# A change to a kernel

A Trainium2 kernel in Tile. Each change is traced through the code before it is run; then its result is given, and at the end why.

## The inputs

The reference program's inputs, by name, type and shape:

~~~text
x: float32 [8, 512, 256]
ctx_1024: float32 [8, 64, 256]
mask_BxSxS2_ik1: int32 [8, 512, 64]
L0_attn_W_q: float32 [256, 256]
L0_attn_W_k: float32 [256, 256]
L0_attn_W_v: float32 [256, 256]
L0_attn_W_o: float32 [256, 256]
L0_attn_W_down_kv: float32 [256, 64]
L0_attn_W_up_k: float32 [64, 256]
L0_attn_W_up_v: float32 [64, 256]
L0_ffn_W_exp: float32 [256, 1024]
L0_ffn_b_exp: float32 [1024]
L0_ffn_up_weights: float32 [10, 512, 2, 2]
L0_ffn_up_bias: float32 [1024]
L0_ffn_down_weights: float32 [10, 512, 2, 2]
L0_ffn_W_con: float32 [1024, 256]
L0_ffn_b_con: float32 [256]
L0_ffn_down_bias: float32 [256]
L1_attn_wq: float32 [1024, 256]
L1_attn_w_kv_down: float32 [128, 256]
L1_attn_w_k_up: float32 [1024, 128]
L1_attn_w_v_up: float32 [1024, 128]
L1_attn_wo: float32 [256, 1024]
L1_xattn_Wq1: float32 [256, 512]
L1_xattn_Wk1: float32 [256, 512]
L1_xattn_Wv1: float32 [256, 512]
L1_xattn_Wk2: float32 [256, 512]
L1_xattn_Wv2: float32 [256, 512]
L1_xattn_Wo: float32 [512, 256]
L1_xattn_bo: float32 [256]
L1_ffn_gamma: float32 [256]
L1_ffn_beta: float32 [256]
L1_ffn_router_w: float32 [8, 256]
L1_ffn_W1: float32 [8, 256, 1024]
L1_ffn_W2: float32 [8, 1024, 256]
~~~

## The kernel

This version passes the check below. Parts that the changes do not touch are left out, as marked.

~~~python
from contextlib import ExitStack, contextmanager
from functools import partial
import numpy as np
import concourse.bass as bass
import concourse.tile as tile
from concourse import mybir
from concourse._compat import with_exitstack
from concourse.masks import make_identity
F32 = mybir.dt.float32
I32 = mybir.dt.int32
AF = mybir.ActivationFunctionType
ALU = mybir.AluOpType
AX = mybir.AxisListType
PSUM = bass.MemoryType.PSUM
P = 128
S = 512
D = 256
S2 = 64
NT = S // P
KC = D // P
NEG = -1.0e30
LN_EPS = 1e-5
SLOT = 2048
BLK = 256
def _pipeline(units, stages, later=None):
    units = list(units)
    for step in range(len(units) + len(stages) - 1):
        for k, stage in enumerate(stages):
            if 0 <= step - k < len(units):
                stage(*units[step - k])
        if later:
            later.pop(0)()
    while later:
        later.pop(0)()
@with_exitstack
def decoder_kernel(ctx: ExitStack, tc: tile.TileContext, a: dict, out: bass.AP):
    nc = tc.nc
    NB = a["x"].shape[0]
    NE = a["mo_w1"].shape[0]
    REGION = NB * S
    NBLK = 2 * REGION // BLK + NE - 1
    ROW = D + NE + 1
    pe, act, dve, pool, sp = nc.tensor, nc.scalar, nc.vector, nc.gpsimd, nc.sync
    const = ctx.enter_context(tc.tile_pool(name="const", bufs=1))
    ring = ctx.enter_context(tc.tile_pool(name="ring", bufs=8))
    work = ctx.enter_context(tc.tile_pool(name="work", bufs=2))
    pp = {}
    @contextmanager
    def psum(name, s, t, o):
        with (
            tc.tile_pool(name=f"ps_s{name}", bufs=s, space=PSUM) as pp["s"],
            tc.tile_pool(name=f"ps_t{name}", bufs=t, space=PSUM) as pp["t"],
            tc.tile_pool(name=f"ps_o{name}", bufs=o, space=PSUM) as pp["o"],
        ):
            yield
    def phase(name):
        return tc.tile_pool(name=name, bufs=2, side="right", reuse_waits="tile")
    def slot(name):
        return ring.tile([P, SLOT], F32, tag="slot", name=name)
    def s_tile(name):
        return pp["s"].tile([P, 2, 512], F32, tag="s", name=name)
    def t_tile(name):
        return pp["t"].tile([P, 4, P], F32, tag="t", name=name)
    def o_tile(name):
        return pp["o"].tile([P, 512], F32, tag="o", name=name)
    n_evac = [0]
    def evac(dst, src):
        n_evac[0] += 1
        if n_evac[0] % 2:
            dve.tensor_copy(dst, src)
        else:
            act.copy(dst, src)
    ident = const.tile([P, P], F32, name="ident")
    make_identity(nc, ident)
    mhalf = const.tile([P, NT], F32, name="mhalf")
    pool.memset(mhalf, -0.5)
    one = const.tile([1, 1], F32, name="one")
    pool.memset(one, 1.0)
    row16 = const.tile([P, 4], F32, name="row16")
    pool.memset(row16, 0.0)
    pool.affine_select(
        out=row16, in_=row16, compare_op=ALU.not_equal, fill=1.0, base=-16, pattern=[[-32, 4]], channel_multiplier=1
    )
    aug = const.tile([P, 1], F32, name="aug")
    dve.tensor_reduce(aug, row16, AX.X, ALU.add)
    noaug = const.tile([P, 1], F32, name="noaug")
    dve.tensor_scalar(noaug, aug, -1.0, 1.0, ALU.mult, ALU.add)
    xs = [const.tile([P, NT, D], F32, name=f"x{b}") for b in range(NB)]
    def load_x(b):
        sp.dma_start(out=xs[b], in_=a["x"][b].rearrange("(i p) d -> p i d", p=P))
    load_x(0)
    def rows(w):
        return w.rearrange("(c p) n -> p c n", p=P)
    w0 = slot("w0")
    wkT = w0[:, 0:512].rearrange("p (c n) -> p c n", c=KC)
    wvT = w0[:, 512:1024].rearrange("p (c n) -> p c n", c=KC)
# ... lines 97 to 99 left out
    wupv = w0[0:64, 1792:2048]
    w1 = slot("w1")
    wq0 = w1[:, 0:1024].rearrange("p (c n) -> p c n", c=KC)
    fall, rise = w1[:, 1024:1536], w1[:, 1536:2048]
    wo0 = const.tile([P, KC, D], F32, name="wo0")
    decay = slot("decay").rearrange("p (i n) -> p i n", i=NT)
    sp.dma_start(out=wkT, in_=rows(a["l0_wkT"]))
    sp.dma_start(out=wvT, in_=rows(a["l0_wvT"]))
    sp.dma_start(out=wdown, in_=rows(a["l0_wdown"]))
    sp.dma_start(out=wq0, in_=rows(a["l0_wq"]))
    sp.dma_start(out=wupk, in_=a["l0_wupk"])
    sp.dma_start(out=wupv, in_=a["l0_wupv"])
    sp.dma_start(out=fall, in_=a["decay"][0].partition_broadcast(P))
    sp.dma_start(out=rise, in_=a["decay"][S - 1].partition_broadcast(P))
    dve.tensor_scalar(rise, rise, float(np.exp(0.01 * (S - 1))), None, ALU.mult)
    for t in (fall, rise):
        dve.tensor_scalar(t, t, noaug, aug, ALU.mult, ALU.add)
    sp.dma_start(out=decay, in_=a["decay"].rearrange("(i p) n -> p i n", p=P))
    sp.dma_start(out=wo0, in_=rows(a["l0_wo"]))
    for b in range(1, NB):
        load_x(b)
    wup = slot("wup").rearrange("p (c n) -> p c n", c=KC)
    wdnT = slot("wdnT").rearrange("p (c n) -> p c n", c=KC)
    sp.dma_start(out=wup, in_=rows(a["ff_wexp"]))
    sp.dma_start(out=wdnT, in_=rows(a["ff_wconT"]))
    upb = const.tile([P, 8], F32, name="upb")
    sp.dma_start(out=upb, in_=a["ff_upb"].rearrange("(c p) -> p c", p=P))
    dnb = const.tile([P, D], F32, name="dnb")
    dnb2 = work.tile([P, D], F32, tag="r", name="dnb2", bufs=1)
    sp.dma_start(out=dnb, in_=a["ff_bcon"].partition_broadcast(P))
    sp.dma_start(out=dnb2, in_=a["ff_dbias"].partition_broadcast(P))
    pool.tensor_tensor(dnb, dnb, dnb2, ALU.add)
    bo1 = const.tile([P, D], F32, name="bo1")
    sp.dma_start(out=bo1, in_=a["xa_bo"].partition_broadcast(P))
    ctxT = const.tile([P, KC, NB * S2], F32, name="ctxT")
    sp.dma_start(out=ctxT, in_=rows(a["ctxT"]))
    small = const.tile([P, 16], F32, name="small")
    sp.dma_start(out=small, in_=a["small"])
    hmask, rev = small[:, 0:8], small[:, 8:16]
    def transposed(dst, src, width=D):
        for c in range(width // P):
            t = t_tile("tT")
            for i in range(NT):
                pe.transpose(t[:, i, :], src[:, i, c * P : (c + 1) * P], ident)
            evac(dst[:, c, :], t.rearrange("p i n -> p (i n)"))
    def x_transposed(b):
        xT = work.tile([P, KC, S], F32, tag="xT", name="xT")
        transposed(xT, xs[b])
        return xT
    def normed(dst, r, on_act=False):
        st = work.tile([P, NT, 6], F32, tag="st", name="st")
        mv = work.tile([P, NT, 2], F32, tag="mv", name="mv")
        ve = work.tile([P, NT], F32, tag="ve", name="ve")
        rs = work.tile([P, NT], F32, tag="rs", name="rs")
        for i in range(NT):
            dve.bn_stats(st[:, i, :], r[:, i, :])
            dve.bn_aggr(mv[:, i, :], st[:, i, :])
        dve.tensor_scalar(ve, mv[:, :, 1], LN_EPS, None, ALU.add)
        pool.tensor_tensor(rs, ve, mhalf, ALU.pow)
        if on_act:
            dve.scalar_tensor_tensor(ve, mv[:, :, 0], -1.0, rs, ALU.mult, ALU.mult)
        for i in range(NT):
            if on_act:
                act.activation(dst[:, i, :], r[:, i, :], AF.Identity, bias=ve[:, i : i + 1], scale=rs[:, i : i + 1])
                continue
            dve.tensor_scalar(
                dst[:, i, :], r[:, i, :], mv[:, i, 0:1], rs[:, i : i + 1], ALU.subtract, ALU.mult
            )
    def r_tile():
        return work.tile([P, NT, D], F32, tag="r", name="r", bufs=1)
    def project_and_norm(b, lhs, w, n, plus, later=None):
        r = r_tile()
        def piece(i2):
            o = o_tile("o_out").rearrange("p (i n) -> p i n", i=2)
            for j in range(2):
                i = 2 * i2 + j
                for c in range(n):
                    pe.matmul(
                        o[:, j, :],
                        lhsT=lhs[:, c, i * P : (i + 1) * P],
                        rhs=w[:, c, :],
                        start=(c == 0),
                        stop=(c == n - 1),
                    )
            dve.tensor_tensor(r[:, 2 * i2 : 2 * i2 + 2, :], o, plus[:, 2 * i2 : 2 * i2 + 2, :], ALU.add)
            if i2 == NT // 2 - 1:
                normed(xs[b], r)
        for i2 in range(NT // 2):
            if later is None:
                piece(i2)
            else:
                later.append(partial(piece, i2))
    def p_tile(n=S, bufs=3):
        return ph.tile([P, 2, n], F32, tag="p", name="p", bufs=bufs)
    def pt_tile():
        return ph.tile([P, 2, NT, P], F32, tag="pt", name="pt")
    def col(name, n):
        return work.tile([P, n], F32, tag=name, name=name, bufs=4)
    def masked_softmax(s, p, m, n, scale, add_or_mult, sums, at):
        mx = col("mx", 2)
        nm = col("nm", 2)
        op, reduced = add_or_mult
        for j in range(2):
            dve.tensor_tensor_reduce(
                out=p[:, j, 0:n],
                in0=s[:, j, 0:n],
                in1=m,
                scale=1.0,
                scalar=-3.0e38,
                op0=op,
                op1=reduced,
                accum_out=mx[:, j : j + 1],
            )
        dve.tensor_scalar(nm, mx, -scale, None, ALU.mult)
        for j in range(2):
            act.activation(
                p[:, j, 0:n], p[:, j, 0:n], AF.Exp,
                bias=nm[:, j : j + 1], scale=scale, accum_out=sums[:, at + j : at + j + 1],
            )
    def probs_transposed(p, pt, n):
        for j in range(2):
            t = t_tile("tP")
            for k in range(n):
                pe.transpose(t[:, k, :], p[:, j, k * P : (k + 1) * P], ident)
            evac(pt[:, j, 0:n, :], t[:, 0:n, :])
    def butterfly_ops(bfly, bias_row, ahead=4):
        def in_turn(*operands):
            tc.keep_in_program_order(pool.tensor_tensor(*operands))
        def coef(name, k, at, rows_):
            w = bfly.tile([P, 512], F32, tag="coef", name="coef", bufs=ahead + 1)
            sp.dma_start(out=w[0:rows_], in_=a[name][k, at].partition_broadcast(rows_))
            return w
        def stage(name, k, ys, cross):
            stride = 2**k
            nb = 512 // stride
            to_a, to_b = cross
            for y, rows_, n in ys:
                v = y.rearrange("p c (k two s) -> p c k two s", two=2, s=stride)
                va, vb = [[v[:, c, :, j, :] for c in range(n)] for j in range(2)]
                def temp(name):
                    t = bfly.tile([P, KC, 512], F32, tag=name, name=name, bufs=1)
                    return [t[0:rows_, c].rearrange("p (k s) -> p k s", s=stride) for c in range(n)]
                def scaled_by(dst, src, w, rows_=rows_):
                    in_turn(dst, src, w[0:rows_].rearrange("p (k s) -> p k s", s=stride), ALU.mult)
                t1, t2 = temp("bt1"), temp("bt2")
                for at, dst, src in ((to_a, t1, vb), (to_b, t2, va), (0, va, va), (3, vb, vb)):
                    for c in range(n):
                        yield partial(coef, name, k, at, rows_) if c == 0 else None, partial(scaled_by, dst[c], src[c]), True
                    if at in (0, 3):
                        for c in range(n):
                            yield None, partial(in_turn, src[c], src[c], (t1 if at == 0 else t2)[c], ALU.add), False
        def stages():
            row = bias_row.unsqueeze(1)
            for k in range(10):
                yield from stage("ff_upw", k, ((wup, P, KC), (row, 1, 1)), (1, 2))
            for k in reversed(range(10)):
                yield from stage("ff_dnw", k, ((wdnT, P, KC),), (2, 1))
        waiting, coefs, last = [], 0, None
        for fetch, run, mult in stages():
            waiting.append((fetch and fetch(), run, mult))
            coefs += fetch is not None
            while coefs == ahead:
                w, run, mult = waiting.pop(0)
                if w is not None:
                    last, coefs = w, coefs - 1
                run(*([last] if mult else []))
                yield
        for w, run, mult in waiting:
            last = w if w is not None else last
            run(*([last] if mult else []))
            yield
    live = {}
    def qk_tiles():
        q = ph.tile([P, S], F32, tag="q", name="q")
        k = ph.tile([P, S], F32, tag="k", name="k")
        return q, k
    def l0_prepare(b):
        def turn(c):
            if c == 0:
                live["xT", b] = work.tile([P, KC, S], F32, tag="xT", name="xT")
            t = t_tile("tT")
            for i in range(NT):
                pe.transpose(t[:, i, :], xs[b][:, i, c * P : (c + 1) * P], ident)
            act.copy(live["xT", b][:, c, :], t.rearrange("p i n -> p (i n)"))
        def latent():
            xT = live["xT", b]
            latT = work.tile([P, S], F32, tag="lat", name="lat")
            o = t_tile("o_lat").rearrange("p i n -> p (i n)")
            for k in range(KC):
                pe.matmul(o[0:64, :], lhsT=wlat[:, k, :], rhs=xT[:, k, :], start=(k == 0), stop=(k == KC - 1))
            act.copy(latT[0:64, :], o[0:64, :])
            live["lat", b] = latT
        def values():
            latT = live["lat", b]
            v = vaug[b % 2]
            s = s_tile("s_v")
            for t in range(NT):
                pe.matmul(
                    s[:, t // 2, (t % 2) * D : (t % 2 + 1) * D],
                    lhsT=latT[0:64, t * P : (t + 1) * P],
                    rhs=wupv,
                    start=True,
                    stop=True,
                )
            act.copy(
                v[:, :, 0:272].rearrange("p i (h n) -> p i h n", n=17)[:, :, :, 0:16],
                s.rearrange("p j (i h n) -> p (j i) h n", i=2, n=16),
            )
            live["att", b] = work.tile([P, NT, D], F32, tag="att", name="att")
        return [partial(turn, 0), partial(turn, 1), latent, values]
    def l0_project(b, g):
        xT, latT = live["xT", b], live["lat", b]
        q, k = qk_tiles()
        s = s_tile("s_qk")
        for c in range(KC):
            pe.matmul(s[:, 0, :], lhsT=wq0[:, c, g * P : (g + 1) * P], rhs=xT[:, c, :], start=(c == 0), stop=(c == KC - 1))
        pe.matmul(s[:, 1, :], lhsT=wupk[:, g * P : (g + 1) * P], rhs=latT[0:64, :], start=True, stop=True)
        act.copy(q, s[:, 0, :])
        act.activation(k, s[:, 1, :], AF.Identity, bias=aug)
        live["qk", b, g] = q, k
        live["mx", b, g] = col("mx", 16).rearrange("p (i j) -> p i j", i=NT)
        live["diag", b, g] = diags[g % 2]
    def l0_maxima(b, g, i):
        q, k = live["qk", b, g]
        mx = live["mx", b, g]
        for pair in range(2):
            s = s_tile("s_sc")
            for j in range(2):
                h = 32 * (2 * pair + j)
                pe.matmul(
                    s[:, j, :], lhsT=q[h : h + 32, i * P : (i + 1) * P], rhs=k[h : h + 32, :], start=True, stop=True
                )
            for j in range(2):
# ... lines 333 to 349 left out
    def l0_shift(b, g):
# ... lines 351 to 360 left out
        for name, x, tab in (("kr", k, rise), ("kf", k, fall), ("qf", q, fall), ("qr", q, rise)):
            t = ph.tile([P, S], F32, tag=name, name=name)
# ... lines 363 to 365 left out
    def l0_probs(b, g, kt):
# ... lines 367 to 380 left out
        for s in s2:
            pt = ph.tile([P, 2, S], F32, tag="pt", name="pt", bufs=3)
# ... lines 383 to 385 left out
    def l0_values(b, g, kt):
        pts = live.pop(("pt", b, g, kt))
        if kt == 0:
            live["o", b, g] = o_tile("o_pv")
        v, o = vaug[b % 2], live["o", b, g]
        for h in range(4):
            n = (4 * g + h) * 17
            pe.matmul(
                o[32 * h : 32 * h + 32, :],
                lhsT=v[:, kt, n : n + 32],
                rhs=pts[h // 2][:, h % 2, :],
                start=(kt == 0),
                stop=(kt == NT - 1),
            )
        if kt == NT - 1:
            oT = ph.tile([P, S], F32, tag="oT", name="oT", bufs=1)
            act.copy(oT, live.pop(("o", b, g)))
            live["oT", b, g] = oT
            del live["st", b, g], live["diag", b, g]
    def l0_finish(b, g):
        oT, att = live.pop(("oT", b, g)), live["att", b]
        t = t_tile("tO")
        for i in range(NT):
            pe.transpose(t[:, i, :], oT[:, i * P : (i + 1) * P], ident)
        t = t.rearrange("p i (h n) -> p i h n", n=32)
        rsum = col("rsum", 16).rearrange("p (i h) -> p i h", i=NT)
        dve.reciprocal(rsum, t[:, :, :, 16])
        dve.tensor_tensor(
            att[:, :, g * 64 : (g + 1) * 64].rearrange("p i (h n) -> p i h n", h=4),
            t[:, :, :, 0:16],
            rsum.unsqueeze(3).to_broadcast([P, NT, 4, 16]),
            ALU.mult,
        )
    def l0_output(b):
        aT = ph.tile([P, KC, S], F32, tag="aT", name="aT", bufs=1)
        r = r_tile()
        def turn(c):
            t = t_tile("tT")
            for i in range(NT):
                pe.transpose(t[:, i, :], live["att", b][:, i, c * P : (c + 1) * P], ident)
            act.copy(aT[:, c, :], t.rearrange("p i n -> p (i n)"))
        def product(i2):
            o = t_tile("o_out").rearrange("p (j i) n -> p j (i n)", j=2)
            for j in range(2):
                i = 2 * i2 + j
                for c in range(KC):
                    pe.matmul(
                        o[:, j, :], lhsT=aT[:, c, i * P : (i + 1) * P], rhs=wo0[:, c, :], start=(c == 0), stop=(c == KC - 1)
                    )
            dve.tensor_tensor(r[:, 2 * i2 : 2 * i2 + 2, :], o, xs[b][:, 2 * i2 : 2 * i2 + 2, :], ALU.add)
            if i2 == 1:
                normed(xs[b], r, on_act=True)
        return [partial(turn, 0), partial(turn, 1), partial(product, 0), partial(product, 1)]
    with tc.tile_pool(name="bfly", bufs=1, side="right") as bfly, phase("l0_self") as ph, psum("a", 3, 1, 1):
        vaug = [ph.tile([P, NT, 288], F32, name=f"vaug{n}", bufs=1) for n in range(2)]
        mneg = ph.tile([P, NT, P], F32, name="mneg", bufs=1)
        pool.memset(mneg, 0.0)
        for n in range(2):
            pool.memset(vaug[n], 1.0)
        scored = slot("scored").rearrange("p (h n) -> p h n", h=4)
        diags = [slot(f"diag{i}").rearrange("p (i h n) -> p i h n", i=NT, h=4) for i in range(2)]
        dve.tensor_tensor(wkT, wkT, wvT, ALU.add)
        o = o_tile("o_wlat")
        for c in range(KC):
            for k in range(KC):
                pe.matmul(
                    o[:, c * 64 : (c + 1) * 64],
                    lhsT=wkT[:, k, c * P : (c + 1) * P],
                    rhs=wdown[:, k, :],
                    start=(k == 0),
                    stop=(k == KC - 1),
                )
        dve.tensor_copy(wlat.rearrange("p c n -> p (c n)"), o[:, 0 : KC * 64])
        bias_row = bfly.tile([1, 1024], F32, name="bias_row")
        sp.dma_start(out=bias_row, in_=a["ff_bexp"].rearrange("(o n) -> o n", o=1))
        butterfly = butterfly_ops(bfly, bias_row)
        units = [(b, g) for b in range(NB) for g in range(4)]
        later = []
        for piece in l0_prepare(0):
            piece()
        for u in units[:2]:
            l0_project(*u)
        for u in units[:2]:
            for i in range(NT):
                l0_maxima(*u, i)
            if u == units[0]:
                l0_shift(*u)
        l0_project(*units[2])
        for n, (b, g) in enumerate(units):
            ahead2 = units[n + 2] if n + 2 < len(units) else None
            if g == 0 and b + 1 < NB:
                later.extend(l0_prepare(b + 1))
            for kt in range(NT):
                l0_probs(b, g, kt)
                if kt:
                    l0_values(b, g, kt - 1)
                elif n:
                    l0_values(*units[n - 1], NT - 1)
                if ahead2:
                    l0_maxima(*ahead2, kt)
                if kt == 1 and n + 1 < len(units):
                    l0_shift(*units[n + 1])
                if kt == 2 and n:
                    l0_finish(*units[n - 1])
                    if g == 0:
                        later.extend(l0_output(b - 1))
                if later:
                    later.pop(0)()
                for _ in range(3 - kt % 2):
                    next(butterfly, None)
                if kt == NT - 1 and n + 3 < len(units):
                    l0_project(*units[n + 3])
        l0_values(*units[-1], NT - 1)
        l0_finish(*units[-1])
        later.extend(l0_output(NB - 1))
        for piece in later:
            piece()
        for _ in butterfly:
            pass
        o = o_tile("o_bias")
        for f in range(8):
            pe.matmul(o[:, f : f + 1], lhsT=bias_row[0:1, f * P : (f + 1) * P], rhs=one, start=True, stop=True)
        dve.tensor_tensor(upb, o[:, 0:8], upb, ALU.add)
    ctx.enter_context(psum("b", 2, 2, 2))
    wqT = slot("wqT").rearrange("p (c n) -> p c n", c=KC)
    turned = slot("turned").rearrange("p (two j n) -> p two j n", two=2, j=2)
    kd_ku = slot("kd_ku")
    wkdT = kd_ku[:, 0:256].rearrange("p (c n) -> p c n", c=KC)
    wkuT = kd_ku[:, 256:1280]
    wvuT = slot("vu")[:, 0:1024]
    woT1 = slot("woT1").rearrange("p (c n) -> p c n", c=8)
    tabs = slot("tabs")
    cs = tabs[:, 0:1024].rearrange("p (t n) -> p t n", t=2)
    causal = tabs[:, 1024:1536]
    sp.dma_start(out=wqT, in_=rows(a["at_wqT"]))
    sp.dma_start(out=wkdT, in_=rows(a["at_wkdT"]))
    sp.dma_start(out=wkuT, in_=a["at_wkuT"])
    sp.dma_start(out=wvuT, in_=a["at_wvuT"])
    sp.dma_start(out=cs[:, 0, :], in_=a["rope"][0])
    for h in range(0, P, 32):
        sp.dma_start(out=cs[h : h + 32, 1, :], in_=a["rope"][1][h ^ 32 : (h ^ 32) + 32, :])
    sp.dma_start(out=causal, in_=a["causal"])
    sp.dma_start(out=woT1, in_=rows(a["at_woT"]))
    def l0x_pre(b, i):
        if i:
            return
        xT = x_transposed(b)
        bd = work.tile([P, KC, 8, S2], F32, tag="att", name="bd")
        for c in range(KC):
            pool.tensor_tensor(
                bd[:, c],
                ctxT[:, c, b * S2 : (b + 1) * S2].unsqueeze(1).to_broadcast([P, 8, S2]),
                hmask.unsqueeze(2).to_broadcast([P, 8, S2]),
                ALU.mult,
            )
        mi = ph.tile([P, NT, S2], I32, tag="mi", name="mi")
        sp.dma_start(out=mi, in_=a["mask"][b].rearrange("(i p) k -> p i k", p=P))
        bias = ph.tile([P, NT, S2], F32, tag="bias", name="bias")
        dve.tensor_scalar(bias, mi, 1.0, 1.0e9, ALU.subtract, ALU.mult)
        v2 = ph.tile([P, 8, 32], F32, tag="v2", name="v2")
        pool.memset(v2, 0.0)
        for j in range(2):
            sp.dma_start(
                out=v2[64 * j : 64 * (j + 1), :, 16 * j : 16 * (j + 1)],
                in_=a["ctx"][b * S2 : (b + 1) * S2, :].rearrange("k (h two n) -> k h two n", two=2, n=16)[:, :, j, :],
            )
        live["xT", b], live["bd", b], live["bias", b], live["v2", b] = xT, bd, bias, v2
    def l0x_scores(b, i):
        xT, bd, bias = live["xT", b], live["bd", b], live["bias", b]
        s = s_tile("s_xs")
        for c in range(KC):
            pe.matmul(
                s[:, c, :],
                lhsT=xT[:, c, i * P : (i + 1) * P],
                rhs=bd[:, c].rearrange("p h k -> p (h k)"),
                start=True,
                stop=True,
            )
        p = p_tile().rearrange("p j n -> p (j n)")[:, 0:1024].rearrange("p (h k) -> p h k", h=16)
        mx, sums = col("mx16", 16), col("sums16", 16)
# ... lines 566 to 578 left out
    def l0x_transposes(b, i):
        p, sums = live.pop(("p", b, i))
        pf = p.rearrange("p h k -> p (h k)")
        pt = pt_tile().rearrange("p j k n -> p (j k) n")
        for c in range(2):
            t = t_tile("tP")
            for h in range(4):
                pe.transpose(t[:, h, :], pf[:, (4 * c + h) * P : (4 * c + h + 1) * P], ident)
            evac(pt[:, 4 * c : 4 * c + 4, :], t)
        live["pt", b, i] = pt, sums
    def l0x_values(b, i):
        pt, sums = live.pop(("pt", b, i))
        v2 = live["v2", b]
        o = o_tile("o_xpv")
        for h in range(8):
            pe.matmul(o[:, h * 32 : (h + 1) * 32], lhsT=pt[:, h, :], rhs=v2[:, h, :], start=True, stop=True)
        rsum = col("rsum16", 16)
        dve.reciprocal(rsum, sums)
# ... lines 597 to 599 left out
        dve.tensor_tensor(
            r[:, i, :].rearrange("p (h n) -> p h n", h=16),
            o[:, 0:D].rearrange("p (h n) -> p h n", h=16),
            rsum.unsqueeze(2).to_broadcast([P, 16, 16]),
            ALU.mult,
        )
        pool.tensor_tensor(r[:, i, :], r[:, i, :], xs[b][:, i, :], ALU.add)
        if i == NT - 1:
            normed(xs[b], r)
# ... lines 609 to 612 left out
    def big_tile(name, bufs=1):
        return ph.tile([P, 8, S], F32, tag="big", name=name, bufs=bufs)
    def ffn_up(b):
        xT = x_transposed(b)
        g = big_tile("g", 2)
        for f2 in range(4):
            s = s_tile("s_h")
            for j in range(2):
                f = 2 * f2 + j
                for c in range(KC):
                    pe.matmul(
                        s[:, j, :],
                        lhsT=wup[:, c, f * P : (f + 1) * P],
                        rhs=xT[:, c, :],
                        start=(c == 0),
                        stop=(c == KC - 1),
                    )
            for j in range(2):
                f = 2 * f2 + j
                act.activation(g[:, f, :], s[:, j, :], AF.Gelu, bias=upb[:, f : f + 1])
        xb = work.tile([P, NT, D], F32, tag="att", name="xb")
        pool.tensor_tensor(xb, xs[b], dnb.unsqueeze(1).to_broadcast([P, NT, D]), ALU.add)
        live["g", b] = g, xb
    def ffn_down(b):
        g, xb = live.pop(("g", b))
        project_and_norm(b, g, wdn, 8, xb)
    with phase("l0_ffn") as ph:
        wdn = ph.tile([P, 8, D], F32, tag="wdn", name="wdn", bufs=1)
        for f in range(0, 8, 2):
            t = t_tile("tW")
            for j in range(4):
                pe.transpose(t[:, j, :], wdnT[:, j % 2, (f + j // 2) * P : (f + j // 2 + 1) * P], ident)
            evac(wdn[:, f : f + 2, :].rearrange("p f n -> p (f n)"), t.rearrange("p j n -> p (j n)"))
        _pipeline([(b,) for b in range(NB)], [ffn_up, ffn_down])
    dram = ctx.enter_context(tc.tile_pool(name="dram", bufs=1, space=bass.MemoryType.DRAM))
    rows_in = dram.tile([NE * REGION, ROW], F32, name="rows_in")
    total = dram.tile([NB * S + P, D], F32, name="total")
    keep = ctx.enter_context(tc.tile_pool(name="routing", bufs=1))
    inumbers = keep.tile([P, NB * NT + NE], I32, name="inumbers")
    numbers = keep.tile([P, NB * NT + NE], F32, name="numbers")
    tokens_at = keep.tile([P, NB * NT + 1], F32, name="tokens_at")
    pool.iota(inumbers[:, 0 : NB * NT + 1], pattern=[[P, NB * NT + 1]], base=0, channel_multiplier=1)
    dve.tensor_copy(tokens_at, inumbers[:, 0 : NB * NT + 1])
    zero = keep.tile([P, ROW], F32, name="zero")
    pool.memset(zero, 0.0)
    dve.tensor_copy(zero[:, D + NE : D + NE + 1], tokens_at[:, NB * NT : NB * NT + 1])
    fills = rows_in.rearrange("(n r p) d -> n p r d", p=P, r=NT)
    for n in range(NE * REGION // (NT * P)):
        sp.dma_start(out=fills[n], in_=zero.unsqueeze(1).to_broadcast([P, NT, ROW]))
    def l1_prepare(b, c):
        cols = slice(c * P, (c + 1) * P)
        def share():
            xT = x_transposed(b)
            latT = work.tile([P, S], F32, tag="lat", name="lat")
            o = o_tile("o_lat")
            for k in range(KC):
                pe.matmul(o, lhsT=wkdT[:, k, :], rhs=xT[:, k, :], start=(k == 0), stop=(k == KC - 1))
            evac(latT, o)
            live["xT", b], live["lat", b] = xT, latT
        def q_and_k():
            xT, latT = live["xT", b], live["lat", b]
            s = s_tile("s_q")
            for kc in range(KC):
                pe.matmul(s[:, 0, :], lhsT=wqT[:, kc, cols], rhs=xT[:, kc, :], start=(kc == 0), stop=(kc == KC - 1))
            pe.matmul(s[:, 1, :], lhsT=wkuT[:, cols], rhs=latT, start=True, stop=True)
            qk = ph.tile([P, 2, S], F32, tag="qk", name="qk", bufs=2)
            other = turned[:, c % 2]
            dve.tensor_tensor(qk, s, cs[:, 0, :].unsqueeze(1).to_broadcast([P, 2, S]), ALU.mult)
            dve.tensor_tensor(other, s, cs[:, 1, :].unsqueeze(1).to_broadcast([P, 2, S]), ALU.mult)
            for h in range(0, P, 32):
                g = h ^ 32
                pool.dma_start(out=qk[h : h + 32], in_=other[g : g + 32], accum_op=ALU.add)
            live["qk", b, c] = qk
        def v():
            latT = live["lat", b]
            t = t_tile("t_v")
            for j in range(NT):
                pe.matmul(t[:, j, :], lhsT=latT[:, j * P : (j + 1) * P], rhs=wvuT[:, cols], start=True, stop=True)
            v = ph.tile([P, NT, P], F32, tag="vc", name="vc", bufs=3)
            act.copy(v, t)
            qk = live.pop(("qk", b, c))
            live["qkv", b, c] = qk[:, 0, :], qk[:, 1, :], v
        return ([share] if c == 0 else []) + [q_and_k, v]
    ahead = [piece for b in range(NB) for c in range(8) for piece in l1_prepare(b, c)]
    def l1_pre(b, c, i):
        if (b, c, i) == (0, 0, 0):
            for _ in range(3):
                ahead.pop(0)()
        due = {0: [], 1: [0], 2: [1], 3: []}[i] if c < 7 else {0: [0], 1: [1], 2: [2], 3: []}[i]
        for _ in due:
            if ahead:
                ahead.pop(0)()
    def scaled(p, sums, n):
        rsum = col("rsum", 4)
        dve.reciprocal(rsum[:, 0:2], sums[:, 0:2])
        for j in range(2):
            dve.tensor_scalar(p[:, j, 0:n], p[:, j, 0:n], rsum[:, j : j + 1], None, ALU.mult)
    put_off = []
    def nothing(*_):
        pass
    def l1_scores(b, c, i):
        q, k, _ = live["qkv", b, c]
# ... lines 715 to 722 left out
        sums = col("sums", 4)
# ... lines 724 to 726 left out
    def l1_transposes(b, c, i):
        pt = pt_tile()
        probs_transposed(live.pop(("p", b, c, i)), pt, i + 1)
        live["pt", b, c, i] = pt
    def out_tile(b, c, i):
        if i == 0:
            live["o", b, c] = o_tile("o_pv")
        return live["o", b, c][:, i * P : (i + 1) * P]
    def out_done(b, c, w, n, plus, then=None):
        if c == 0:
            live["aT", b] = big_tile("aT")
        aT = live["aT", b]
        evac(aT[:, c, :], live.pop(("o", b, c)))
        if c == n - 1:
            project_and_norm(b, aT, w, n, plus(), put_off)
            if then:
                then(b)
    def l1_values(b, c, i):
        pt = live.pop(("pt", b, c, i))
        _, _, v = live["qkv", b, c]
# ... lines 747 to 773 left out
    for dst, name in ((wk2, "xa_wk2"), (wv2, "xa_wv2"), (wq1, "xa_wq1"), (wk1, "xa_wk1"), (wv1, "xa_wv1"), (wo1, "xa_wo")):
        sp.dma_start(out=dst, in_=rows(a[name]))
# ... lines 776 to 788 left out
    def l1x_pre(b, c, i):
        if i:
            return
        if c == 0:
# ... lines 793 to 798 left out
            vx = work.tile([P, S], F32, tag="lat", name="vx")
# ... lines 800 to 820 left out
        v = ph.tile([P, NT, P], F32, tag="vc", name="vc")
# ... lines 822 to 824 left out
        q, k, _ = live["qkv", b, c]
        p = p_tile(S + S2, bufs=4)
        sums = col("sums", 4)
# ... lines 828 to 840 left out
    def l1x_transposes(b, c, i):
        p = live.pop(("p", b, c, i))
        pt = pt_tile()
        probs_transposed(p, pt, NT)
        t = t_tile("tP2")
        for j in range(2):
            pe.transpose(t[0:S2, j, :], p[:, j, S : S + S2], ident)
        pt2 = ph.tile([P, 2, P], F32, tag="pt2", name="pt2")
        evac(pt2[0:S2], t[0:S2, 0:2, :])
        live["pt", b, c, i] = pt, pt2
    def l1x_values(b, c, i):
        pt, pt2 = live.pop(("pt", b, c, i))
        _, _, v = live["qkv", b, c]
# ... lines 854 to 867 left out
        def plus():
            xb = work.tile([P, NT, D], F32, tag="att", name="xb")
            pool.tensor_tensor(xb, xs[b], bo1.unsqueeze(1).to_broadcast([P, NT, D]), ALU.add)
            return xb
        if i == NT - 1:
            out_done(b, c, wo1, 4, plus, routed)
    gb = keep.tile([P, 2, KC], F32, name="gb")
    sp.dma_start(out=gb[:, 0, :], in_=a["mo_gamma"].rearrange("(c p) -> p c", p=P))
    sp.dma_start(out=gb[:, 1, :], in_=a["mo_beta"].rearrange("(c p) -> p c", p=P))
    rw = keep.tile([P, KC, NE], F32, name="rw")
    sp.dma_start(out=rw, in_=rows(a["mo_rwT"]))
    ones = keep.tile([P, P], F32, name="ones")
    under = keep.tile([P, P], F32, name="under")
# ... lines 881 to 884 left out
    steps = keep.tile([P, REGION // BLK], F32, name="steps")
    region = keep.tile([P, NE], F32, name="region")
    count = keep.tile([P, NE], F32, name="count")
# ... lines 888 to 893 left out
    def e_tile(name):
        return work.tile([P, NT, NE], F32, tag=name, name=name, bufs=1)
    def e_col(name):
        return work.tile([P, NT], F32, tag=name, name=name, bufs=1)
    def over_e(c):
        return c.unsqueeze(2).to_broadcast([P, NT, NE])
    def over_i(c):
        return c.unsqueeze(1).to_broadcast([P, NT, NE])
    def route_norm(b):
        z = keep.tile([P, NT, ROW], F32, tag="zr", name="z")
        normed(z[:, :, 0:D], xs[b])
        dve.tensor_scalar(xs[b], xs[b], 2.0, None, ALU.mult)
        sp.dma_start(out=total[b * S : (b + 1) * S, :].rearrange("(i p) d -> p i d", p=P), in_=xs[b])
        live["z", b] = z
    def route_transposes(b):
        z = live["z", b]
        xnT = work.tile([P, KC, S], F32, tag="xT", name="xnT")
# ... lines 911 to 937 left out
        act.activation(pr, pr, AF.Exp, scale=1.0 / 1.5)
# ... lines 939 to 954 left out
        both, z = e_tile("both"), live["z", b]
# ... lines 956 to 959 left out
    def route_places(b):
        picks, both = live.pop(("picks", b))
# ... lines 962 to 973 left out
        for k in range(2):
            dve.tensor_tensor(hit, picks[k], rank, ALU.mult)
            dve.tensor_reduce(place, hit, AX.X, ALU.add)
            row = work.tile([P, NT], I32, tag=f"irow{k}", name="irow", bufs=2)
# ... lines 978 to 985 left out
    def routed(b):
        put_off.extend(partial(f, b) for f in (route_norm, route_transposes, route_picks, route_places))
# ... lines 988 to 993 left out
    ph = ctx.enter_context(phase("l1_experts"))
    def f_tile(name, shape):
        return ph.tile(shape, F32, name=name, bufs=1)
# ... lines 997 to 1024 left out
    itab = ph.tile([1, 2, NBLK], I32, name="itab", bufs=1)
# ... lines 1026 to 1034 left out
    def moe_load(n):
        cells = ph.tile([1, 2], I32, tag="cells", name="cells", bufs=8)
        dve.tensor_copy(cells, itab[:, :, n])
        e = sp.value_load(cells[0:1, 0:1], min_val=0, max_val=NE - 1)
        m = sp.value_load(cells[0:1, 1:2], min_val=0, max_val=NE * REGION // BLK - 1)
        w1 = slot("we1").rearrange("p (c n) -> p c n", c=KC)
        w2 = slot("we2").rearrange("p (f n) -> p f n", f=8)
        xr = ph.tile([P, BLK // P, ROW], F32, tag="xr", name="xr", bufs=5)
        sp.dma_start(out=xr, in_=by_block[bass.ds(m, 1)].rearrange("o p i d -> p (o i) d"))
        sp.dma_start(out=w1, in_=a["mo_w1"][bass.ds(e, 1)].rearrange("o (c p) n -> p (o c) n", p=P))
        sp.dma_start(out=w2, in_=a["mo_w2"][bass.ds(e, 1)].rearrange("o (f p) n -> p (o f) n", p=P))
        live["load", n] = xr, w1, w2, cells
    def moe_pre(n):
        xr = live["load", n][0]
        xnT = ph.tile([P, KC, BLK], F32, tag="xnT", name="xnT")
# ... lines 1050 to 1061 left out
    def moe_up(n):
        _, w1, _, _ = live["load", n]
        xnT = live.pop(("xnT", n))
        h = ph.tile([P, 8, BLK], F32, tag="h", name="h")
# ... lines 1066 to 1079 left out
    def moe_down(n):
        h = live.pop(("h", n))
        xr, _, w2, cells = live.pop(("load", n))
# ... lines 1083 to 1092 left out
        wt = ph.tile([P, BLK // P, NE], F32, tag="wt", name="wt", bufs=2)
        share = ph.tile([P, BLK // P], F32, tag="share", name="share", bufs=2)
        to = ph.tile([P, BLK // P], I32, tag="to", name="to", bufs=4)
# ... lines 1096 to 1102 left out
        y = ph.tile([P, BLK // P, D], F32, tag="y", name="y", bufs=3)
# ... lines 1104 to 1114 left out
    for b in range(NB):
        t = ph.tile([P, NT, D], F32, tag="last", name="last", bufs=4)
        sp.dma_start(out=t, in_=total[b * S : (b + 1) * S, :].rearrange("(i p) d -> p i d", p=P))
        y = ph.tile([P, NT, D], F32, tag="y_out", name="y_out", bufs=2)
        normed(y, t, on_act=True)
        sp.dma_start(out=out[b].rearrange("(i p) d -> p i d", p=P), in_=y)
def _shape_constants():
# ... lines 1122 to 1129 left out
    rope = np.stack([np.tile(cos.T, (2, 1)), np.tile(sin.T, (2, 1))])
# ... lines 1131 to 1137 left out
def _padded_heads(w):
    w = w.reshape(w.shape[0], -1, 16)
    return np.pad(w, ((0, 0), (0, 0), (0, 16))).reshape(w.shape[0], -1)
# ... lines 1141 to 1143 left out
    def maps(w):
        return w.transpose(0, 2, 3, 1).reshape(10, 4, 512)
# ... lines 1146 to 1159 left out
        "ff_upw": maps(i["L0_ffn_up_weights"]),
        "ff_upb": i["L0_ffn_up_bias"],
        "ff_dnw": maps(i["L0_ffn_down_weights"]),
# ... lines 1163 to 1185 left out
def kernel(**inputs):
# ... lines 1187 to 1190 left out
    for name, v in _arrays(inputs).items():
        arrays[f"in_{name}"] = v
        args[name] = nc.dram_tensor(f"in_{name}", v.shape, mybir.dt.from_np(v.dtype), kind="ExternalInput").ap()
    out = nc.dram_tensor("out_0", arrays["in_x"].shape, F32, kind="ExternalOutput").ap()
# ... lines 1195 to 1199 left out
~~~

## The check

Each version is built for the chip and then run in the instruction-level simulator with its race detector on. The run must end, and the outputs must be finite and agree with the reference within bounds. A version can fail by a data race, a semaphore race, a deadlock, NaN or inf, wrong values, a read of memory that it has not written, or a refusal by the build. The simulator fills memory that was never written with NaN and refuses most reads of bytes that still belong to an earlier tile. Tile gives a tile its slot at its first write; tiles of one tag take their slots in the order in which the code first writes them, while other ready work may be reordered; a deadlock over slots is found when the kernel is built.

## Change 1, to the kernel above

~~~diff
--- before.py
+++ after.py
@@ -118,10 +118,12 @@
     sp.dma_start(out=wo0, in_=rows(a["l0_wo"]))
     for b in range(1, NB):
         load_x(b)
-    wup = slot("wup").rearrange("p (c n) -> p c n", c=KC)
-    wdnT = slot("wdnT").rearrange("p (c n) -> p c n", c=KC)
-    sp.dma_start(out=wup, in_=rows(a["ff_wexp"]))
-    sp.dma_start(out=wdnT, in_=rows(a["ff_wconT"]))
+    wupT, wdn = slot("wupT"), slot("wdn")
+    maps_at = [
+        (wupT[32 * w : 32 * w + 8, 0:1792], wdn[32 * w : 32 * w + 8, 0:1792], wupT[64 + 32 * w : 68 + 32 * w, 0:1536])
+        for w in range(2)
+    ]
+    wupT, wdn = [t.rearrange("p (f n) -> p f n", f=8) for t in (wupT, wdn)]
     upb = const.tile([P, 8], F32, name="upb")
     sp.dma_start(out=upb, in_=a["ff_upb"].rearrange("(c p) -> p c", p=P))
     dnb = const.tile([P, D], F32, name="dnb")
@@ -222,52 +224,148 @@
             for k in range(n):
                 pe.transpose(t[:, k, :], p[:, j, k * P : (k + 1) * P], ident)
             evac(pt[:, j, 0:n, :], t[:, 0:n, :])
-    def butterfly_ops(bfly, bias_row, ahead=4):
-        def in_turn(*operands):
-            tc.keep_in_program_order(pool.tensor_tensor(*operands))
-        def coef(name, k, at, rows_):
-            w = bfly.tile([P, 512], F32, tag="coef", name="coef", bufs=ahead + 1)
-            sp.dma_start(out=w[0:rows_], in_=a[name][k, at].partition_broadcast(rows_))
-            return w
-        def stage(name, k, ys, cross):
-            stride = 2**k
-            nb = 512 // stride
-            to_a, to_b = cross
-            for y, rows_, n in ys:
-                v = y.rearrange("p c (k two s) -> p c k two s", two=2, s=stride)
-                va, vb = [[v[:, c, :, j, :] for c in range(n)] for j in range(2)]
-                def temp(name):
-                    t = bfly.tile([P, KC, 512], F32, tag=name, name=name, bufs=1)
-                    return [t[0:rows_, c].rearrange("p (k s) -> p k s", s=stride) for c in range(n)]
-                def scaled_by(dst, src, w, rows_=rows_):
-                    in_turn(dst, src, w[0:rows_].rearrange("p (k s) -> p k s", s=stride), ALU.mult)
-                t1, t2 = temp("bt1"), temp("bt2")
-                for at, dst, src in ((to_a, t1, vb), (to_b, t2, va), (0, va, va), (3, vb, vb)):
-                    for c in range(n):
-                        yield partial(coef, name, k, at, rows_) if c == 0 else None, partial(scaled_by, dst[c], src[c]), True
-                    if at in (0, 3):
-                        for c in range(n):
-                            yield None, partial(in_turn, src[c], src[c], (t1 if at == 0 else t2)[c], ALU.add), False
-        def stages():
-            row = bias_row.unsqueeze(1)
-            for k in range(10):
-                yield from stage("ff_upw", k, ((wup, P, KC), (row, 1, 1)), (1, 2))
-            for k in reversed(range(10)):
-                yield from stage("ff_dnw", k, ((wdnT, P, KC),), (2, 1))
-        waiting, coefs, last = [], 0, None
-        for fetch, run, mult in stages():
-            waiting.append((fetch and fetch(), run, mult))
-            coefs += fetch is not None
-            while coefs == ahead:
-                w, run, mult = waiting.pop(0)
-                if w is not None:
-                    last, coefs = w, coefs - 1
-                run(*([last] if mult else []))
+    def butterflies(bfly):
+        in_turn = tc.keep_in_program_order
+        names = ("ff_dnw", "ff_upw")
+        low, high, by_unit = {}, {}, {}
+        for (raw, units, pairs_), n in zip(maps_at, names):
+            raw = raw.rearrange("c (k r j) -> c k r j", k=7, r=4)
+            sp.dma_start(out=raw, in_=a[n][0:7].rearrange("k r (c j) -> c k r j", j=64))
+            high[n] = pairs_.rearrange("c (k r j) -> c k r j", k=3, r=4)
+            sp.dma_start(out=high[n], in_=a[n][7:10].rearrange("k r (c j) -> c k r j", j=P))
+            by_unit[n] = units.rearrange("c (k e p) -> c k e p", k=7, e=2)
+            for k in range(7):
+                to = by_unit[n][:, k].rearrange("c e (q r t) -> c e r q t", r=2, t=2**k)
+                of = raw[:, k].rearrange("c e (q t) -> c e q t", t=2**k)
+                other = (1, 2) if n == "ff_upw" else (2, 1)
+                for r in range(2):
+                    pool.tensor_copy(to[:, 0, r], of[:, 3 * r])
+                    pool.tensor_copy(to[:, 1, r], of[:, other[r]])
+        swap = bfly.tile([P, 7, P], F32, name="swap", bufs=1)
+        for k in range(7):
+            to = swap[:, k].rearrange("p (q r t) -> p q r t", r=2, t=2**k)
+            of = ident.rearrange("p (q r t) -> p q r t", r=2, t=2**k)
+            for r in range(2):
+                pool.tensor_copy(to[:, :, r], of[:, :, 1 - r])
+        bias = bfly.tile([P, 8], F32, name="bias_up", bufs=1)
+        sp.dma_start(out=bias, in_=a["ff_bexp"].rearrange("(c p) -> p c", p=P))
+        coefs = bfly.tile([P, 2, 160], F32, name="coefs", bufs=1)
+        own, partner, pairs = {}, {}, {}
+        for w, n in enumerate(names):
+            c = coefs[:, w, 0:112].rearrange("p (k e c) -> p k e c", k=7, e=2)
+            own[n], partner[n] = c[:, :, 0], c[:, :, 1]
+            pairs[n] = coefs[:, w, 112:160].rearrange("p (k r c) -> p k r c", k=3, r=4)
+        for _ in range(4):
+            yield
+        for w, n in enumerate(names):
+            t = t_tile("tC").rearrange("p i n -> p (i n)")
+            for k in range(7):
+                for e in range(2):
+                    at = (2 * k + e) * 8
+                    pe.transpose(t[:, at : at + 8], by_unit[n][:, k, e], ident[32 * w : 32 * w + 8, 32 * w : 32 * w + 8])
+            for k in range(3):
+                for r in range(4):
+                    at = 112 + (4 * k + r) * 4
+                    pe.transpose(t[:, at : at + 4], high[n][:, k, r], ident[64 + 32 * w : 68 + 32 * w, 64 + 32 * w : 68 + 32 * w])
+            act.copy(coefs[:, w], t[:, 0:160])
+            yield
+        def turned(z, name):
+            for c in range(KC):
+                x = bfly.tile([P, 8, P], F32, tag="v", name="wT", bufs=2)
+                sp.dma_start(out=x.rearrange("p f n -> p (f n)"), in_=a[name][c * P : (c + 1) * P, :])
                 yield
-        for w, run, mult in waiting:
-            last = w if w is not None else last
-            run(*([last] if mult else []))
-            yield
+                yield
+                for h in range(2):
+                    t = t_tile("tW")
+                    for j in range(4):
+                        pe.transpose(t[:, j, :], x[:, 4 * h + j], ident)
+                    in_turn(act.copy(z[:, 4 * h : 4 * h + 4, c * P : (c + 1) * P], t))
+                    yield
+        def matrices(n, done):
+            stages = range(7) if n == "ff_dnw" else reversed(range(7))
+            late = []
+            last = None
+            for k in stages:
+                v = bfly.tile([P, 8, P], F32, tag="v", name="v", bufs=2)
+                for h in range(2):
+                    m = bfly.tile([P, 4, P], F32, tag="bs", name="bs", bufs=3)
+                    for j in range(4):
+                        c = 4 * h + j
+                        x = bfly.tile([P, P], F32, tag="bx", name="bx", bufs=2)
+                        in_turn(act.activation(x, swap[:, k], AF.Identity, scale=partner[n][:, k, c : c + 1]))
+                        in_turn(
+                            dve.scalar_tensor_tensor(m[:, j], ident, own[n][:, k, c : c + 1], x, ALU.mult, ALU.add)
+                        )
+                        if j % 2:
+                            if len(late) > 1 or (late and j > 1):
+                                late.pop(0)()
+                            yield
+                    def product(v=v, m=m, h=h, last=last):
+                        t = t_tile("tB")
+                        for j in range(4):
+                            pe.matmul(
+                                t[:, j, :],
+                                lhsT=m[:, j],
+                                rhs=ident if last is None else last[:, 4 * h + j],
+                                start=True,
+                                stop=True,
+                            )
+                        in_turn(act.copy(v[:, 4 * h : 4 * h + 4], t))
+                    late.append(product)
+                last = v
+            for product in late:
+                product()
+                yield
+            done.append(last)
+        def within(z, m):
+            for c in range(0, 8, 2):
+                t = t_tile("tB").rearrange("p (c i) n -> p c (i n)", c=2)
+                for j in range(2):
+                    pe.matmul(t[:, j, :], lhsT=m[:, c + j], rhs=z[:, c + j, :], start=True, stop=True)
+                in_turn(act.copy(z[:, c : c + 2, :], t))
+                yield
+        def between(n, z, k):
+            s = 1 << (k - 7)
+            for c in range(8):
+                if c & s:
+                    continue
+                block = (c // (2 * s)) * s + c % s
+                off = (1, 2) if n == "ff_upw" else (2, 1)
+                x = bfly.tile([P, 4, P], F32, tag="bs", name="bz", bufs=3).rearrange("p (r i) n -> p r (i n)", r=2)
+                for r in range(2):
+                    at = pairs[n][:, k - 7, off[r], block : block + 1]
+                    in_turn(act.activation(x[:, r], z[:, c + (s if r == 0 else 0)], AF.Identity, scale=at))
+                for r in range(2):
+                    at = pairs[n][:, k - 7, 3 * r, block : block + 1]
+                    to = z[:, c + r * s]
+                    in_turn(dve.scalar_tensor_tensor(to, to, at, x[:, r], ALU.mult, ALU.add))
+                yield
+        done = []
+        yield from turned(wdn, "ff_wconT")
+        for k in (9, 8, 7):
+            yield from between("ff_dnw", wdn, k)
+        yield from matrices("ff_dnw", done)
+        yield from within(wdn, done[0])
+        yield from turned(wupT, "ff_wexp")
+        yield from matrices("ff_upw", done)
+        t = t_tile("tB").rearrange("p i n -> p (i n)")
+        for c in range(8):
+            pe.matmul(t[:, c : c + 1], lhsT=done[1][:, c], rhs=bias[:, c : c + 1], start=True, stop=True)
+        in_turn(dve.tensor_copy(bias, t[:, 0:8]))
+        yield from within(wupT, done[1])
+        for k in (7, 8, 9):
+            yield from between("ff_upw", wupT, k)
+            s = 1 << (k - 7)
+            y = bfly.tile([P, 2, 8], F32, tag="by", name="by", bufs=2)
+            c4 = pairs["ff_upw"][:, k - 7].rearrange("p r (q t) -> p r q t", t=s)
+            b4 = bias.rearrange("p (q r t) -> p r q t", r=2, t=s)
+            y4 = y.rearrange("p e (q r t) -> p e r q t", r=2, t=s)
+            for r in range(2):
+                dve.tensor_tensor(y4[:, 0, r], b4[:, r], c4[:, 3 * r], ALU.mult)
+                dve.tensor_tensor(y4[:, 1, r], b4[:, 1 - r], c4[:, 1 + r], ALU.mult)
+            dve.tensor_tensor(bias, y[:, 0], y[:, 1], ALU.add)
+        dve.tensor_tensor(upb, upb, bias, ALU.add)
+        yield
     live = {}
     def qk_tiles():
         q = ph.tile([P, S], F32, tag="q", name="q")
@@ -456,9 +554,7 @@
                     stop=(k == KC - 1),
                 )
         dve.tensor_copy(wlat.rearrange("p c n -> p (c n)"), o[:, 0 : KC * 64])
-        bias_row = bfly.tile([1, 1024], F32, name="bias_row")
-        sp.dma_start(out=bias_row, in_=a["ff_bexp"].rearrange("(o n) -> o n", o=1))
-        butterfly = butterfly_ops(bfly, bias_row)
+        butterfly = butterflies(bfly)
         units = [(b, g) for b in range(NB) for g in range(4)]
         later = []
         for piece in l0_prepare(0):
@@ -491,8 +587,7 @@
                         later.extend(l0_output(b - 1))
                 if later:
                     later.pop(0)()
-                for _ in range(3 - kt % 2):
-                    next(butterfly, None)
+                next(butterfly, None)
                 if kt == NT - 1 and n + 3 < len(units):
                     l0_project(*units[n + 3])
         l0_values(*units[-1], NT - 1)
@@ -502,10 +597,6 @@
             piece()
         for _ in butterfly:
             pass
-        o = o_tile("o_bias")
-        for f in range(8):
-            pe.matmul(o[:, f : f + 1], lhsT=bias_row[0:1, f * P : (f + 1) * P], rhs=one, start=True, stop=True)
-        dve.tensor_tensor(upb, o[:, 0:8], upb, ALU.add)
     ctx.enter_context(psum("b", 2, 2, 2))
     wqT = slot("wqT").rearrange("p (c n) -> p c n", c=KC)
     turned = slot("turned").rearrange("p (two j n) -> p two j n", two=2, j=2)
@@ -637,12 +728,13 @@
         g, xb = live.pop(("g", b))
         project_and_norm(b, g, wdn, 8, xb)
     with phase("l0_ffn") as ph:
-        wdn = ph.tile([P, 8, D], F32, tag="wdn", name="wdn", bufs=1)
-        for f in range(0, 8, 2):
-            t = t_tile("tW")
-            for j in range(4):
-                pe.transpose(t[:, j, :], wdnT[:, j % 2, (f + j // 2) * P : (f + j // 2 + 1) * P], ident)
-            evac(wdn[:, f : f + 2, :].rearrange("p f n -> p (f n)"), t.rearrange("p j n -> p (j n)"))
+        wup = ph.tile([P, KC, 1024], F32, tag="wup", name="wup", bufs=1)
+        for h in range(2):
+            for c in range(KC):
+                t = t_tile("tW")
+                for j in range(4):
+                    pe.transpose(t[:, j, :], wupT[:, 4 * h + j, c * P : (c + 1) * P], ident)
+                evac(wup[:, c, 512 * h : 512 * (h + 1)], t.rearrange("p j n -> p (j n)"))
         _pipeline([(b,) for b in range(NB)], [ffn_up, ffn_down])
     dram = ctx.enter_context(tc.tile_pool(name="dram", bufs=1, space=bass.MemoryType.DRAM))
     rows_in = dram.tile([NE * REGION, ROW], F32, name="rows_in")
~~~

### Trace

1. Hunks in order.
- Hunk 1: ring tiles `wup` and `wdnT` and their loads give way to `wupT` and `wdn` (tag `slot`). `maps_at` gives staging views at partitions 0/32 (8 rows) and 64/96 (4 rows).
- Hunk 2: `butterfly_ops` becomes `butterflies`. It adds `bfly` tiles `swap`, `bias_up`, `coefs`, tags `v` (2), `bs` (3), `bx` (2), `by` (2), and PSUM tag `t` tiles `tC`, `tW`, `tB`.
- Hunk 3: `bias_row` and its DMA are removed.
- Hunk 4: one `next` per kt.
- Hunk 5: the `o_bias` matmuls and the add into `upb` are removed.
- Hunk 6: `l0_ffn` builds `wup` [P, 2, 1024] from `wupT`, not `wdn` from `wdnT`.

2. Ring slots. Can the later first write of `wupT` and `wdn` starve? Phase a holds w0, w1, decay, wupT, wdn, scored, diag0, diag1: 8 of `bufs=8`. Afterwards wqT, turned, kd_ku, vu, woT1, tabs plus wupT and wdn are again 8. Every tile gets a slot. The writers of `scored` and `diags` are left out.

3. Staging. `raw` is 7·4·64 = 1792 columns, `units` is 7·2·128 = 1792, `high` is 3·4·128 = 1536; all equal the slice widths.
- The Pool copies go from `wupT[32w:32w+8]` to `wdn[32w:32w+8]`, SBUF to SBUF on the same partitions.
- At k=0, q=64 and t=1; at k=3, q=8 and t=8; at k=6, q=1 and t=64. Both e and both r are written, so all of `by_unit` is filled before it is read.
- `swap[:, k]` is filled for r=0,1 from `ident`.

4. The `tC` loop. `t_tile` is [P, 4, 128] fp32, 2048 bytes per partition: one bank. For w=0:
- `pe.transpose(t[:, at : at + 8], by_unit[n][:, k, e], ident[32 * w : 32 * w + 8, ...])` runs 14 times, at = 0, 8, …, 104, with operands on partitions 0–7.
- `pe.transpose(t[:, at : at + 4], high[n][:, k, r], ident[64 + 32 * w : 68 + 32 * w, ...])` runs 12 times, at = 112, 116, …, 156, with operands on partitions 64–67.
- For w=1 the starts are 32 and 96.

All outputs span 128 partitions, and columns 0–159 are written, which is what `act.copy(coefs[:, w], t[:, 0:160])` reads. The Trainium skill, "TensorE: Matmul & The Clock Gate", states that the row tile follows the operands' start partition, at 0/32/64/96. It also states that small-K matmuls in distinct row groups run concurrently, starting a few ns apart. The starts are therefore legal, and the two groups sit in row tiles 0 and 64 (32 and 96 for w=1). K=8 and K=4 both fit a 32-row tile.

5. Does anything separate the transpose at at=104 from the one at at=112?
- They are neighbours on the PE queue with disjoint columns, so no data dependency links them.
- The second one's inputs are the `high` DMA and `ident`. A wait on either refers to SP or Pool, not to completion of the earlier transpose.
- No `in_turn`, copy or `yield` lies between the two loops, and Tile gives two TensorE instructions on one tile queue order only.

The Trainium skill, "PSUM — Partial Sum Buffer", states that different row tiles may not access one bank at the same time and that software must synchronise them. It adds that such writes into one bank × quadrant raise the collision error at 4 or more fp32 columns. Here the widths are 8 and 4, over all four quadrants of one bank. In-order start and end do not prevent overlap in time. The printed `l0_maxima` keeps its row tiles apart, `s[:, j, :]` being a separate bank for each j. This loop does not: it is an unordered bank conflict, at the fifth `next`, and again at the sixth.

6. Reuse of the single `t` bank (`psum("a", 3, 1, 1)`). Each of `tC`, `tW` and `tB` is written and evacuated before its generator yields. `product` allocates and drains its tile inside one call. The next tile waits for the ACT or DVE read, so no tile is held across attention work.

7. Overwrite of staging. `turned(wdn, ...)` writes `wdn` columns c·128 for all 8 f, after both `tC` trips in program order. It is the same tile, so Tile tracks the write after the read. After c=0,1, all 8×256 columns hold weights; `wupT` follows the same path later.

8. Tag `bs`. For m0, `late` is empty and ends at 1. For m1, j=1 does not pop (length 1), j=3 pops product 0, and m1 is appended. This repeats to the last trip: two live tiles of 3.
Tag `v`: v(k+1) is first written by product (k+1, 0) and needs v(k−1) released. Its last reader, product (k, 1), was popped earlier from the FIFO. `done[0]` keeps one slot through `within`; the first `wT` of the up pass takes the other, and the second follows `within`. No cycle forms.

9. Values.
- `m[:, j]` has `own[p]` on the diagonal and `partner[p]` at p^2^k, which is the stage matrix B_k. For up, r=0 takes (0, 1) and r=1 takes (3, 2), as in the old `va = w0·va + w1·vb`, `vb = w3·vb + w2·va`. Down swaps to (2, 1), matching the old cross.
- Each product is m^T·last. Up runs k=6..0 and gives (B6…B0)^T; `within` transposes back and applies B0 first, then 7, 8, 9.
- Down runs 9, 8, 7, then (B0…B6), which applies B6 first. That is the old reversed order.
- In `between`, k=8 has s=2: c=0,1,4,5 give block 0,1,2,3. Both `x[:, r]` are taken before either `to` is overwritten.
- `bias` follows the same stages and is added to `upb`, replacing hunk 5.

10. Hunk 6. `t[:, j]` is the transpose of `wupT[:, 4h+j, c·128…]`, landing at `wup[:, c, 512h + 128j]`, which is unit f = 4h+j as `ffn_up` indexes it. `wdn[:, f, :]` is already [unit, D]. `wup` is bound before `_pipeline` calls the closure. The inner `turned` is local to `butterflies`.

11. Space and operands. The new `bfly` total is 3584+32+1280+8192+6144+1024+128 = 20384 bytes. The old total was 10240+8192+4096 = 22528. `wup` is 8192 bytes, equal to the removed `wdn`. Pool touches SBUF only, each DVE instruction has at most one PSUM input, and every matmul output lies within one bank.

12. Weighing. Slots, space, shapes and arithmetic close. The one fault is in steps 4–5: transposes from row tiles 0 and 64, then 32 and 96, write one `tC` bank back to back with queue order only. It is present on every schedule and comes early in phase a. The forecast is a PSUM bank conflict reported as a data race.

Verdict before the run: it fails with a data race (chance of passing: 17 in 100).

### Result

The version failed with a data race.

~~~text
PsumBankConflict: PSUM bank conflict (core 0): PE WRITE(tC_595) and the earlier PE WRITE(tC_595) both use PSUM bank 6, partitions 0-31, and nothing orders them: the earlier instruction is PE instruction #182 and engine PE is only synchronized with PE instructions through #158. PSUM collision: two Tensor Engine matmuls from different row tiles (stationary operands at SBUF partitions 0 and 64, tiling mode 32x128) write the same PSUM bank quadrant (partitions 0-127 and 0-127) without ordering. The PE array runs different row tiles of one tiling mode concurrently; on trn2 this is NRT error 1004 (PSUM_COLLISION) at 4 or more fp32 columns per matmul and silently wrong sums at 1-2 columns.
Prior Instruction I-609 :  PE Matmult out=[dt.float32@tC_595_set+104:[[512, 128], [1, 8]]] in=[dt.float32@ident_64_set:[[128, 8], [1, 8]], dt.float32@wdn_116_set+1664:[[2048, 8], [1, 128]]] start_tensor_calc=True stop_tensor_calc=True is_transpose=True tile_size=(32, 128) tile_position=(0, 0) 
Current Instruction I-610 :  PE Matmult wait:S[DMAHW4_49]>=64 out=[dt.float32@tC_595_set+112:[[512, 128], [1, 4]]] in=[dt.float32@ident_64_set+8256:[[128, 4], [1, 4]], dt.float32@wupT_115_set+131072:[[2048, 4], [1, 128]]] start_tensor_calc=True stop_tensor_calc=True is_transpose=True tile_size=(32, 128) tile_position=(64, 0) 
~~~

## Trying a fix

Step 5 found this fault: I-609 writes `tC_595` at +104 from row tile 0 and I-610 at +112 from row tile 64, both in bank 6, with PE synchronized only through #158. The repair here is to put a completed wait between the groups, and to keep the order between the two `w` trips.

~~~diff
--- before.py
+++ after.py
@@ -264,9 +264,11 @@
                     at = (2 * k + e) * 8
                     pe.transpose(t[:, at : at + 8], by_unit[n][:, k, e], ident[32 * w : 32 * w + 8, 32 * w : 32 * w + 8])
+            act.copy(coefs[:, w, 0:112], t[:, 0:112])
+            t = t_tile("tC").rearrange("p i n -> p (i n)")
             for k in range(3):
                 for r in range(4):
                     at = 112 + (4 * k + r) * 4
                     pe.transpose(t[:, at : at + 4], high[n][:, k, r], ident[64 + 32 * w : 68 + 32 * w, 64 + 32 * w : 68 + 32 * w])
-            act.copy(coefs[:, w], t[:, 0:160])
+            act.copy(coefs[:, w, 112:160], t[:, 112:160])
             yield
         def turned(z, name):
~~~

Tag `t` has one slot in phase a, so the second `tC` tile's first write waits for the copy of columns 0–111, which itself waits for the row tile 0 transposes. The next trip waits likewise on columns 112–159. The two copies fill the same 160 columns, and no tile is held across a `yield`, so no slot cycle arises. No space is added. What remains is a second fault later in `butterflies` that this early stop hid. Chance of passing: 82 in 100.

The patched version passed the check.

The run confirms the cure: the `high` transposes now wait through the slot of tag `t` for the copy of columns 0–111. The patched version was not run on a chip. It gives up the overlap of the two groups and makes one copy into two. A tile of tag `s`, which lies in another bank, for the `high` group would be another place to mend (not run). The order between the `w` trips was there already, through the old copy and the one slot.

## Why change 1 failed

The deciding rule stands in the message and in the Trainium skill, "PSUM — Partial Sum Buffer": different row tiles may not write one bank × quadrant at once, and software must order them. Disjoint columns do not help. At 8 and 4 columns a chip would likely raise error 1004 too (not run). Before the change, the removed `wdnT` transposes read all 128 partitions, and the `bias_row` matmuls all started at partition 0.

The trace in hindsight. Steps 4 and 5 decided it, and they hold. Step 5 also foresaw that a wait on the `high` DMA would not order the two groups. Step 2 left the writers of `scored` and `diags` to lines not printed. The conflict of row tiles 32 and 96 never came up in the failing run, which stopped at the first pair; the patched version does not have it.

To carry over. When matmuls or PE transposes with K of 64 or less are packed into one PSUM tile, list each operand's start partition. Where the row tile changes within one tiling mode between writes to the same bank and 32-partition quadrant, look for a separate bank, a real wait on the earlier write or an explicit drain, since PE queue order and disjoint columns do not separate row tiles of one tiling mode.
